# A change to a kernel

A Trainium2 kernel in raw Bass. Each change is traced through the code before it is run; then its result is given, and at the end why.

## The kernel

This version passes the check below. Parts that the changes do not touch are left out, as marked.

~~~python
from contextlib import ExitStack
import concourse.bass as bass
from concourse import mybir
ALU = mybir.AluOpType
ACT = mybir.ActivationFunctionType
F32 = mybir.dt.float32
BF16 = mybir.dt.bfloat16
I32 = mybir.dt.int32
U32 = mybir.dt.uint32
AX = mybir.AxisListType.X
P = 128
HEAD_GROUP = 4
# ... lines 13 to 36 left out
        before = self.start(kind, 1) - self.credit
# ... lines 38 to 51 left out
def attention_phase(nc, x, ctx, g_xattn, W, x1s, g_ffn, router_w, router_bias, turned, rows, keep, ffn, scratch, out):
    B, T, C = x.shape
    TC, CC = ctx.shape[1:]
    H, D = 16, C // 16
    E, N = router_w.shape[1], B * T
    KC, QT = C // P, T // P
    HU = H // KC
    ALLC = 3 * T + TC
    Q0, CQ0, K0, KC0 = 0, T, 2 * T, 3 * T
    COLS = (slice(Q0, CQ0), slice(CQ0, K0), slice(K0, KC0), slice(KC0, ALLC))
    STACK, MROWS = 6 * D, 3
    SCALE = 1.0 / D ** 0.5
    RING = 3
# ... lines 65 to 68 left out
    PT_SLOT = {n: i for i, n in enumerate(GROUP[2:])}
# ... lines 70 to 151 left out
    scr = nc.dram_tensor("qk_scratch", (KC, 3, P, ALLC), BF16, kind="Internal").ap()
    mscr = nc.dram_tensor("max_scratch", (KC, 2, 3, HU * T), BF16, kind="Internal").ap()
    with ExitStack() as st:
        def sb(name, shape, dt=F32):
            return st.enter_context(nc.sbuf_tensor(name, shape, dt))
        def sem(name):
            return st.enter_context(nc.semaphore(name))
        banks_s = [st.enter_context(nc.psum_tensor(f"scalar_bank{i}", [P, 512], F32)) for i in range(RING)]
        banks_v = [st.enter_context(nc.psum_tensor(f"vector_bank{i}", [P, 512], F32)) for i in range(RING)]
# ... lines 161 to 167 left out
        wp = sb("w_p", [P, KC, C])
# ... lines 169 to 171 left out
        bv = sb("bv", [P, KC, QT, P])
        bcv = sb("bcv", [P, C])
        bpg = sb("bpg", [P, C])
        gate = sb("gate", [P, 1])
# ... lines 176 to 178 left out
        half = sb("half", [P, QT])
# ... lines 180 to 187 left out
        q32 = sb("q32", [P, ALLC])
        parts = sb("parts", [P, 3, ALLC], BF16)
        stack_all = sb("stack", [P, KC, HU, ALLC], BF16)
        stack = [stack_all[:, c, :, :] for c in range(KC)]
        vst = sb("vst", [P, QT, KC, HU, 32])
        vcst = sb("vcst", [P, KC, HU // 2, 64])
# ... lines 194 to 198 left out
        ct_all = sb("ct", [P, 2, 2, 512])
        ct = [ct_all[:, g, :, :] for g in range(2)]
        usum_all = sb("usum", [P, 4, T])
        usum = {(w, g): usum_all[:, 2 * g + i, :] for i, w in enumerate(("x", "s")) for g in range(2)}
# ... lines 203 to 207 left out
        xn2 = [sb(f"xn2{i}", [P, QT, ROW]) for i in range(2)]
# ... lines 209 to 211 left out
        before, ones = sb("before", [P, P], BF16), sb("ones", [P, P], BF16)
# ... lines 213 to 223 left out
        slot = sb("slot", [P, 2 * QT], U32)
# ... lines 225 to 247 left out
        h_ready = sem("h_ready")
# ... lines 249 to 263 left out
        stack_in = [[sem(f"stack_in{c}{pair}") for pair in range(HU // 2)] for c in range(KC)]
# ... lines 265 to 278 left out
        memory = dict(weights=stack_all[:, :, :, :].rearrange("p c h a -> p (c h a)").bitcast(F32),
                      gathered=pt[0][:, :, :].rearrange("p a b -> p (a b)"),
                      computed=pt[1][:, :, :].rearrange("p a b -> p (a b)"),
                      ident=ident, running=running, banks_x=banks_s[0:2], bank_table=banks_s[2],
                      banks_gu=[banks_v[(RANKS + n) % RING] for n in range(RING)], banks_y=[pv_self, pv_cross])
        experts = ExpertStage(nc, st, ffn, scratch, keep, N, memory)
        flat_parts = parts[:, :, :].rearrange("p s t -> p (s t)").bitcast(F32)
        memory = dict(inputs=[flat.rearrange("p (k t) -> p k t", k=KC) for flat in (
                          xt[:, :, :].rearrange("p t c -> p (t c)"), xn[:, :, :].rearrange("p t c -> p (t c)"),
                          xnT[:, :, :].rearrange("p k t -> p (k t)"), flat_parts[:, 0:KC * T])],
                      sums=[y[:, :, :, :].rearrange("p t h d -> p t (h d)"),
                            yT[:, :, :].rearrange("p k t -> p (k t)").rearrange("p (t c) -> p t c", c=C), xr[:, :, :],
                            xT2[:, :, :].rearrange("p k t -> p (k t)").rearrange("p (t c) -> p t c", c=C)],
                      hidden=usum_all, tanh=wv[:, :, :].rearrange("p k c -> p (k c)"),
                      raw=bv[:, :, :, :].rearrange("p k t c -> p (k t c)"), conv=flat_parts[:, QT * C:],
                      dense=wq_all[:, :, :, :, :].rearrange("p n k c d -> p (n k c d)"),
# ... lines 295 to 301 stand in the diff
            if "pro" not in skip:
                body("pro", 0)
            body("first", 0)
            for b in range(1, B - 1):
                body("mid", b)
            body("last", B - 1)
            body("post", B)
        @block.sync
        def _(sp):
# ... lines 311 to 317 left out
            def first_fills():
                rows = scr[0].rearrange("s (d h) t -> (s d) h t", h=HU)
                by_column = scr[0].rearrange("s p t -> p s t")
                def query_side(heads, done):
                    at = 0
                    for n in (3, 2, 1):
                        sp.dma_start(stack[0][at:at + n * D, heads, 0:K0], rows[0:n * D, heads, 0:K0]).then_inc(done, 16)
                        at += n * D
                def key_side(heads, done):
                    at = 0
                    for first, n in ((0, 2), (0, 2), (0, 1), (2, 1)):
                        sp.dma_start(stack[0][at:at + n * D, heads, K0:ALLC],
                                     rows[first * D:(first + n) * D, heads, K0:ALLC]).then_inc(done, 16)
# ... lines 331 to 343 left out
            def write_parts(kind, b, c):
                sp.wait_ge(split_done, SPLIT.upto(kind, b, c))
                if kind != "pro":
                    for pair in range(HU // 2):
                        if stack_count(pair, b + 1) > 0:
                            sp.wait_ge(stack_in[c][pair], stack_count(pair, b + 1))
                sp.dma_start(scr[c].rearrange("s p t -> p s t"), parts[:, :, :]).then_inc(scr_written, 16)
            def read_stack(kind, b, c, pair, width=2):
# ... lines 352 to 357 left out
                rows = scr[c].rearrange("s (d h) t -> (s d) h t", h=HU)
                at = 0
# ... lines 360 to 363 left out
                at = 0
# ... lines 365 to 400 left out
            def body(kind, b):
                prev, cur, nxt = PARTS[kind]
                if cur:
                    max_rows(kind, b, 0, 1)
                if kind == "last":
                    sp.wait_ge(vector_drained, VU.upto(kind, b, ("v", 1)))
                    sp.wait_ge(xn_ready, B + 1)
                    sp.wait_ge(scr_written, 16 * KC * B)
                    sp.wait_ge(turned_saved, 16 * combine.AHEAD)
                    combine.load_weights(sp)
                    for n in range(combine.AHEAD):
                        combine.load_xT(sp, n)
                if kind == "pro":
                    first_fills()
                elif nxt:
                    write_parts(kind, b, 0)
                    for pair in (0, 1):
                        read_stack(kind, b, 0, pair)
                if kind == "post":
                    sp.wait_ge(vector_drained, VU.upto(kind, b, ("wp", QT - 1)))
                    sp.dma_start(x1s[b - 1].rearrange("(p t) c -> p t c", t=QT), xr[:, :, :]).then_inc(x1_stored, 16)
                    sp.wait_ge(vector_drained, VU.upto(kind, b, ("rT", QT - 1)))
                    sp.dma_start(turned[b - 1], xT2[:, :, :].rearrange("p k t -> p (k t)")).then_inc(turned_saved, 16)
                if cur:
                    max_rows(kind, b, 1, 0)
                if nxt and cur:
                    for pair in range(2, HU // 2):
                        read_stack(kind, b, 0, pair)
                if cur:
                    max_rows(kind, b, 1, 1)
                if kind == "last":
                    sp.wait_ge(scalar_filled, SU.upto(kind, b, ("st", 0, NST - 1)))
                    experts.load_weights(sp, 0)
                    sp.wait_ge(scalar_filled, SU.upto(kind, b, ("st", 1, len(GROUP) - 1)))
                    experts.load_weights(sp, 1)
                if nxt:
                    write_parts(kind, b, 1)
                if kind == "pro":
                    read_stack(kind, b, 1, 0, width=HEAD_GROUP)
                    max_rows(kind, b, 0, 0)
                    read_stack(kind, b, 1, 2, width=HEAD_GROUP)
                elif nxt:
                    for pair in range(HU // 2):
                        if pair == 2:
                            max_rows(kind, b, 0, 0)
                        read_stack(kind, b, 1, pair)
# ... lines 447 to 465 left out
        def _(pool):
# ... lines 467 to 520 left out
            def scatter(n, i):
# ... lines 522 to 540 left out
                src = xn2[1 - own_rows if i >= QT and n == B else own_rows]
# ... lines 542 to 544 left out
            def split_max(kind, b, c, g):
# ... lines 546 to 553 left out
                src = nmax[c][:, :, HEAD_GROUP * g:HEAD_GROUP * (g + 1), :].rearrange("p q h s -> p q (h s)")
# ... lines 555 to 563 left out
            def mask_group(kind, b, c, g):
                for k, name in enumerate(GROUP):
# ... lines 566 to 574 left out
                    else:
                        step = {"B": 3 * P, "C": 2 * P}[name[0]]
# ... lines 577 to 585 left out
            def low_parts(kind, b, c):
                pool.wait_ge(m_ready, 4 * SPLIT.upto(kind, b, c))
                pool.tensor_tensor(parts[:, 2, :], q32[:, :], parts[:, 1, :], ALU.subtract).then_inc(split_done, 1)
            def body(kind, b):
# ... lines 590 to 633 left out
                    mask_group(kind, b, 1, 1)
            body("pro", 0)
            pool.wait_ge(setup_vec, 7)
            pool.wait_ge(y_added, 4)
            pool.wait_ge(route_vec, 5)
            over_batches(pool, body, skip=("pro",))
# ... lines 640 to 646 stand in the diff
                act.wait_ge(weights_in, 16 * NW)
                act.activation(gate[:, :], gate[:, :], ACT.Tanh).then_inc(gate_ready, 1)
                act.wait_ge(route_loaded, 16 * ROUTE_LOADS)
                act.activation(gate2[:, :], gate2[:, :], ACT.Tanh).then_inc(gate2_ready, 1)
            def bank(kind, name):
                return banks_s[SU.slot(kind, name, RING)]
            def transposed(kind, b):
                for t in range(QT):
                    act.wait_ge(scalar_filled, SU.upto(kind, b, ("xT", t)))
                    ps = bank(kind, ("xT", t))
                    if t == QT - 1:
                        act.activation(ctxT[:, :], ps[:, KC * P:(KC + 1) * P], ACT.Copy)
                    src = ps[:, 0:KC * P].rearrange("p (k t) -> p k t", k=KC)
                    act.activation(xnT[:, :, t * P:(t + 1) * P], src, ACT.Copy).then_inc(scalar_drained, 1)
            def projected(kind, b, c):
# ... lines 662 to 664 left out
                for i, cols in enumerate(COLS):
# ... lines 666 to 678 left out
                    act.activation(parts[:, 0, cols], q32[:, cols], ACT.Copy).then_inc(h_ready, 1)
                    if i in (1, 2):
                        middle_part(kind, b, c, i - 1)
            def middle_part(kind, b, c, i):
                act.wait_ge(r_ready, 4 * SPLIT.upto(kind, b, c) - 3 + i)
                act.activation(parts[:, 1, COLS[i]], q32[:, COLS[i]], ACT.Copy).then_inc(m_ready, 1)
            def unnormalised(kind, b, w, c, g):
# ... lines 686 to 692 left out
                act.activation(usum[w, g][:, :], (pv_cross if w == "x" else pv_self)[:, :], ACT.Copy).then_inc(pv_drained, 1)
# ... lines 694 to 720 left out
            def body(kind, b):
                prev, cur, nxt = PARTS[kind]
                for c in range(KC):
                    if nxt and c == 0:
                        transposed(kind, b)
                        if cur:
                            next_rows(kind, b)
                    if kind == "pro" and c == 0:
                        act.wait_ge(setup_vec, 6)
                    if nxt:
                        projected(kind, b, c)
                    for k in range(NST if cur else 0):
                        exponentials(kind, b, c, k)
                        if nxt and k < 2:
                            middle_part(kind, b, c, 2 + k)
                        if prev:
                            finished_rows(kind, b, c, k)
                        if (c, k) == ROUTE_EXP and prev:
                            route_exp(b)
                        if c == 1 and k == 3:
                            unnormalised(kind, b, "x", 0, 1)
                        if c == 1 and k == 8:
                            unnormalised(kind, b, "s", 0, 1)
                        if k == 18:
                            unnormalised(kind, b, "x", c, 0)
                    if cur:
                        unnormalised(kind, b, "s", c, 0)
                        if c == 1:
                            unnormalised(kind, b, "x", 1, 1)
                            unnormalised(kind, b, "s", 1, 1)
                    elif nxt:
                        for i in (2, 3):
                            middle_part(kind, b, c, i)
                        if c == 0:
                            gates()
                    elif c == 0:
                        combine.scalar_setup(act)
                        combine.tanh(act, 0)
                    else:
                        route_exp(b)
                        act.wait_ge(xn2_ready, B)
                        act.wait_ge(scattered, 16 * 2 * QT * (B - 1))
                        act.activation(xn2[B % 2][:, :, 0:C], xn2[(B - 1) % 2][:, :, 0:C], ACT.Copy).then_inc(twin_ready, 1)
# ... lines 764 to 768 left out
        def _(dve):
# ... lines 770 to 1037 left out
            def body(kind, b):
                prev, cur, nxt = PARTS[kind]
                if cur:
                    values(kind, b, 1)
                    cross_values(kind, b, 1)
                if kind == "pro":
                    for t in range(QT):
                        ln_stats(1, t)
                    ln_aggregate(1)
                if prev:
                    for w in ("x", "s"):
                        normalise(kind, b, 1, 1, w)
                if kind == "pro":
                    for t in range(QT):
                        ln_apply(1, t)
                    weights_placed()
                for c in range(KC):
                    for i in range(4):
                        if i < 3 and (cur if c == 0 else nxt) and kind != "pro":
                            maxima(kind, b, 1 - c, (2 * i, 2 * i + 1))
                        if nxt:
                            subtract_part(kind, b, c, i)
                        if kind == "pro" and i > 0:
                            low_part(kind, b, c, i - 1)
                    if kind == "pro":
                        low_part(kind, b, c, 3)
                        if c == 0:
                            rest_placed()
                            next_rows()
                        else:
                            maxima(kind, b, 0, range(SM_PRE))
                    for k in range(NST):
                        beside(kind, b, c, k)
                    if cur:
                        for w in ("x", "s"):
                            normalise(kind, b, c, 0, w)
# ... lines 1074 to 1320 left out
            def body(kind, b):
                prev, cur, nxt = PARTS[kind]
                if cur:
                    value_products(kind, b, 1)
                    cross_value_products(kind, b, 1)
                if nxt:
                    transpose_inputs(kind, b)
                if prev:
                    for w in ("x", "s"):
                        transpose_sums(kind, b, 1, 1, w)
                if kind == "pro":
                    weights_placed()
                if nxt:
                    pe.wait_ge(scalar_drained, SU.upto(kind, b, ("xT", QT - 1)))
                for c in range(KC):
                    for i in range(4):
                        if nxt:
                            projections(kind, b, c, (i,))
                        if (c, i) == (1, 0) and cur and nxt:
                            transpose_sums(kind, b, 0, 0, "s")
                        if i < 3 and (cur if c == 0 else nxt) and kind != "pro":
                            for k in (2 * i, 2 * i + 1):
                                max_unit(kind, b, 1 - c, k)
                    if kind == "pro" and c == 1:
                        rest_placed()
                        for k in range(SM_PRE):
                            max_unit(kind, b, 0, k)
                    main(kind, b, c)
# ... lines 1349 to 1357 left out
LANES = 8
ROW = 264
# ... lines 1360 to 1367 left out
class ExpertStage:
    RING = 3
    XLANES = 12
    GU_LAG, DOWN_LAG = 2, 4
    def __init__(self, nc, st, W, sc, keep, N, memory):
        ER, C, I = W["expert_gate_w"].shape
        KC, RING = C // P, self.RING
        NT = expert_tiles(N, ER)
        NB = (NT + P - 1) // P
        self.W, self.memory, self.keep = W, memory, keep
        self.N, self.ER, self.E, self.C, self.I, self.KC, self.NT, self.NB = N, ER, ER + 1, C, I, KC, NT, NB
        self.NSTEPS = NT + self.DOWN_LAG
        self.rows = sc["rows"]
        self.SPARE = ER * bucket(N)
        E = ER + 1
        def sb(name, shape, dt=F32):
            return st.enter_context(nc.sbuf_tensor(name, shape, dt))
        def sem(name):
            return st.enter_context(nc.semaphore(name))
        def carve(region, *sizes):
            out, at = [], 0
# ... lines 1389 to 1393 left out
        self.flat = memory["weights"]
        weights = self.flat[:, 0:ER * self.ALLW].rearrange("p (e w) -> p e w", e=ER)
# ... lines 1396 to 1399 left out
        self.xT = [v.rearrange("p (k t) -> p k t", k=KC) for v in views[:RING]]
# ... lines 1401 to 1424 left out
        self.gu_filled, self.silu_ready, self.h_ready = sem("cgu_filled"), sem("silu_ready"), sem("ch_ready")
# ... lines 1426 to 1439 left out
    def write_tails(self, sp, experts):
        sp.wait_ge(self.tails_ready, 1)
        for e in experts:
            row = sp.value_load(self.tails_i[0:1, e:e + 1], min_val=0, max_val=self.SPARE - P)
            sp.dma_start(self.rows[bass.ds(row, P), :], self.tail[:, e:e + ROW]).then_inc(self.tails_in, 16)
# ... lines 1445 to 1449 left out
    def sync(self, sp, between):
        sp.wait_ge(self.tails_in, 16 * self.NTAILS)
        for i in range(self.NT):
# ... lines 1453 to 1455 left out
                sp.wait_ge(self.y_saved[j % LANES], 16 * (j // LANES + 1))
            row = self.first_row if i == 0 else self.row_of(sp, i)
            sp.dma_start(self.xg[r], self.rows[bass.ds(row, P), :]).then_inc(self.x_in[r], 16)
            between(sp, i)
    def gpsimd_setup(self, pool):
# ... lines 1461 to 1468 stand in the diff
            pool.sem_inc(self.passed, 1)
            pool.indirect_dma_start(
                out=self.rows[:, :],
                out_offset=bass.IndirectOffsetOnAxis(ap=self.xg[r][:, self.C:self.C + 1].bitcast(U32), axis=0),
                in_=self.yo[i % LANES], in_offset=None).then_inc(self.y_saved[i % LANES], 16)
    def scalar(self, act):
        RING, NT, GU_LAG = self.RING, self.NT, self.GU_LAG
        psX, psGU = self.memory["banks_x"], self.memory["banks_gu"]
        for j in range(NT + GU_LAG):
            if j < NT:
# ... lines 1479 to 1481 left out
                act.activation(self.xT[j % RING].rearrange("p k t -> p (k t)"), psX[j % 2][:, 0:self.C],
                               ACT.Copy).then_inc(self.xT_drained, 1)
            i = j - GU_LAG
            if 0 <= i < NT:
                act.wait_ge(self.gu_filled, i + 1)
                if i >= RING:
                    act.wait_ge(self.h_ready, i - RING + 1)
                act.activation(self.sg[i % RING], psGU[i % RING][:, 0:P], ACT.Silu).then_inc(self.silu_ready, 1)
    def vector_tails(self, dve):
        dve.tensor_copy(self.tails_i[:, :], self.memory["running"][:, :]).then_inc(self.tails_ready, 1)
    def vector_table(self, dve):
# ... lines 1493 to 1497 left out
        E, ER, NB, NT = self.E, self.ER, self.NB, self.NT
# ... lines 1499 to 1511 left out
        src = 0
        for d in (1, 2, 4, 8):
            dve.tensor_copy(ends[1 - src][:, 0:d], ends[src][:, 0:d])
            link(dve.tensor_tensor(ends[1 - src][:, d:E], ends[src][:, d:E], ends[src][:, 0:E - d], ALU.add))
            src = 1 - src
# ... lines 1517 to 1530 left out
    def vector_turned(self, dve):
        NB, NT, turned = self.NB, self.NT, self.memory["bank_table"]
# ... lines 1533 to 1535 left out
    def stage(self, dve, i):
        at = dve.value_load(self.table[0:1, i:i + 1], min_val=0, max_val=(self.ER - 1) * self.ALLW)
# ... lines 1538 to 1548 left out
    def vector(self, dve):
        RING, NT, GU_LAG, DOWN_LAG = self.RING, self.NT, self.GU_LAG, self.DOWN_LAG
# ... lines 1551 to 1573 left out
    def tensor(self, pe, hidden_ready):
        RING, NT, KC, C = self.RING, self.NT, self.KC, self.C
        psX, psGU, psY = self.memory["banks_x"], self.memory["banks_gu"], self.memory["banks_y"]
        ident, flat = self.memory["ident"], self.flat
# ... lines 1578 to 1581 left out
        at = down_rows(0)
        for j in range(self.NSTEPS):
# ... lines 1584 to 1591 left out
            if 0 <= i < NT:
# ... lines 1593 to 1596 left out
                if i >= RING:
                    pe.wait_ge(self.h_ready, i - RING + 1)
                pe.wait_ge(self.weights_staged, i + 1)
                for m in range(2):
                    for c in range(KC):
                        last = pe.matmul(psGU[q][:, m * P:(m + 1) * P], self.staged[q][:, c, m, :], self.xT[q][:, c, :],
# ... lines 1603 to 1605 left out
            if 0 <= i < NT:
                pe.wait_ge(self.h_ready, i + 1)
                if i >= 2:
                    pe.wait_ge(self.y_drained, i - 1)
                pe.matmul(psY[i % 2][:, 0:C], self.hT[i % RING], flat[:, bass.ds(at + KC * 2 * self.I, C)], start=True,
                          stop=True).then_inc(self.y_filled, 1)
                if i + 1 < NT:
# ... lines 1613 to 1641 stand in the diff
        self.loaded, self.conv_ready = sem("d_loaded"), sem("d_conv_ready")
        self.pe_setup = sem("d_pe_setup")
        self.x1_in = [sem(f"d_x1_in{i}") for i in range(4)]
        self.xT_in = [sem(f"d_xT_in{i}") for i in range(4)]
        self.got_in = [sem(f"got_in{i}") for i in range(4)]
        self.saved = [sem(f"d_saved{i}") for i in range(4)]
# ... lines 1648 to 1675 stand in the diff
        for r in range(LANES):
            sp.wait_ge(self.experts.y_saved[r], 16 * ((NT - r + LANES - 1) // LANES))
# ... lines 1678 to 1700 stand in the diff
        act.wait_ge(self.pe_setup, 1)
# ... lines 1702 to 1713 stand in the diff
        self.experts.write_tails(act, range(12, self.experts.ER))
# ... lines 1715 to 1739 stand in the diff
        dve.tensor_tensor(h, h, psU[:, :], ALU.mult).then_inc(self.h_ready, 1)
    def scale_down(self, dve):
# ... lines 1742 to 1783 stand in the diff
            for a in range(self.TAPS):
# ... lines 1785 to 1835 stand in the diff
    B, T, C = x.shape
    N, QT, E = B * T, T // P, router_w.shape[1]
    attention = dict(Wk=Wk, bk=bk, Wq=Wq, bq=bq, Wv=Wv, bv=bv, Wck=Wck, bck=bck, Wcq=Wcq, bcq=bcq, Wcv=Wcv, bcv=bcv,
                     Wp=Wp, bp=bp)
    ffn = dict(router_w=router_w, router_bias=router_bias, expert_gate_w=expert_gate_w, expert_up_w=expert_up_w,
               expert_down_w=expert_down_w, conv_w=conv_w, shared_up_w=shared_up_w, shared_down_w=shared_down_w)
    def dram(name, shape, dt=F32):
        return nc.dram_tensor(name, shape, dt, kind="Internal").ap()
    x1 = dram("x1", (B, T, C))
    scratch = dict(
        turned=dram("turned_rows", (B, P, C // P * T)),
        rows=dram("rows", (first_unused(N, E - 1) + (E - 1 + LANES) * P, ROW)))
    with ExitStack() as st:
        keep = dict(weight=st.enter_context(nc.sbuf_tensor("keep_weight", [P, B * 2, QT], F32)),
                    starts=st.enter_context(nc.sbuf_tensor("keep_starts", [P, E], F32)))
        attention_phase(nc, x, ctx_512, g_xattn, attention, x1, g_ffn, router_w, router_bias, scratch["turned"],
                        scratch["rows"], keep, ffn, scratch, out)
# ... lines 1853 to 1868 left out
    for i, (shape, dtype) in enumerate(_OUTS):
# ... lines 1870 to 1874 left out
~~~

## The check

Each version is built for the chip and then run in the instruction-level simulator with its race detector on. The run must end, and the outputs must be finite and agree with the reference within bounds. A version can fail by a data race, a semaphore race, a deadlock, NaN or inf, wrong values, a read of memory that it has not written, or a refusal by the build. The simulator fills memory that was never written with NaN and refuses most reads of bytes that still belong to an earlier tile.

## Change 1, to the kernel above

~~~diff
--- before.py
+++ after.py
@@ -295,7 +295,16 @@
                       got=[pt[g][:, :, :].rearrange("p a b -> p (a b)") for g in range(2)], ident=ident, gate=gate2,
                       banks_t=banks_s[0:2], banks_d=[pv_self, pv_cross],
                       hole_banks=[(pv_self, pv_cross), (banks_v[(RANKS + 1) % RING], banks_v[(RANKS + 2) % RING])],
-                      loop_banks=[(banks_v[0], banks_v[1]), (banks_v[2], banks_s[2])])
+                      loop_banks=[(banks_v[0], banks_v[1], banks_s[0]), (banks_v[2], banks_s[1], banks_s[2])],
+                      late_rows=stack_all[:, :, :, :].rearrange("p c h a -> p (c h a)").bitcast(F32),
+                      more_inputs=[flat[:, 0:KC * T].rearrange("p (k t) -> p k t", k=KC) for flat in (
+                          q32, xn2[0][:, :, :].rearrange("p t c -> p (t c)"), xn2[1][:, :, :].rearrange("p t c -> p (t c)"),
+                          bv[:, :, :, :].rearrange("p k t c -> p (k t c)"))],
+                      half_sums=wp[:, :, :].rearrange("p k (m i) -> p m k i", m=2),
+                      pair=flat_parts[:, QT * C + 3 * C:QT * C + 3 * C + T],
+                      raw_gate=vcst[:, :, :, :].rearrange("p c h d -> p (c h d)"),
+                      mixed=[vst[:, :, :, :, :].rearrange("p t c h d -> p (t c h d)"),
+                             ct_all[:, :, :, :].rearrange("p g j t -> p (g j t)")])
         combine = CombineStage(nc, st, x1s, ffn, scratch, keep, out, experts, memory)
         block = st.enter_context(nc.Block())
         def over_batches(eng, body, skip=()):
@@ -640,7 +649,9 @@
             for i in range(2 * QT):
                 scatter(B, i)
             pool.wait_ge(experts.yo_padded, 1)
-            experts.gpsimd(pool)
+            combine.gpsimd_setup(pool)
+            experts.gpsimd(pool, combine.early_mixes)
+            combine.gpsimd(pool)
         @block.scalar
         def _(act):
             def gates():
@@ -1461,8 +1472,9 @@
         pool.iota(self.num_i[:, :], pattern=[[P, self.NB]], base=0, channel_multiplier=1).then_inc(self.pool_setup, 1)
         pool.iota(self.jump[:, :], pattern=[[0, self.E]], base=bucket(self.N), channel_multiplier=0,
                   allow_small_or_imprecise_dtypes=True).then_inc(self.pool_setup, 1)
-    def gpsimd(self, pool):
+    def gpsimd(self, pool, between):
         for i in range(self.NT):
+            between(pool, i)
             r = i % self.XLANES
             pool.wait_ge(self.x_in[r], 16 * (i // self.XLANES + 1))
             pool.wait_ge(self.y_drained, i + 1)
@@ -1613,29 +1625,38 @@
                     at = down_rows(i + 1)
 class CombineStage:
     AHEAD = 4
+    BY_POOL = 2
     def __init__(self, nc, st, x1s, W, sc, keep, out, experts, memory):
         B, T, C = out.shape
         QT, KC = T // P, C // P
         I = W["shared_up_w"].shape[1]
         TAPS = W["conv_w"].shape[2]
         PAD = TAPS - 1
+        assert TAPS == 3 and T % 2 == 0
         self.x1s, self.W, self.keep, self.out, self.experts = x1s, W, keep, out, experts
         self.rows_turned = sc["turned"]
         R0 = first_result(B * T, experts.ER)
         self.results = sc["rows"][R0:R0 + 2 * B * T, :].rearrange("(b p m) w -> b p m w", p=P, m=2 * QT)
         self.B, self.T, self.C, self.QT, self.KC, self.I, self.TAPS, self.PAD = B, T, C, QT, KC, I, TAPS, PAD
-        def sb(name, shape, dt=F32):
-            return st.enter_context(nc.sbuf_tensor(name, shape, dt))
         def sem(name):
             return st.enter_context(nc.semaphore(name))
         self.psT, self.psD = memory["banks_t"], memory["banks_d"]
         self.hole_banks, self.loop_banks = memory["hole_banks"], memory["loop_banks"]
-        self.at, self.xT = memory["sums"], memory["inputs"]
-        self.th, self.h = memory["tanh"], [memory["hidden"][:, i, :] for i in range(self.AHEAD)]
+        rows = memory["late_rows"]
+        self.at = memory["sums"] + [rows[:, i * QT * C:(i + 1) * QT * C].rearrange("p (t c) -> p t c", c=C) for i in range(B - 4)]
+        self.xT = [(memory["inputs"] + memory["inputs"] + memory["more_inputs"] + memory["inputs"])[n] for n in range(B)]
+        at = (B - 4) * QT * C
+        self.th, self.h = memory["tanh"], [memory["hidden"][:, i, :] for i in range(self.AHEAD)] + [rows[:, at:at + T]]
         self.conv_raw = memory["raw"][:, 0:C * TAPS].rearrange("p (c a) -> p c a", a=TAPS)
         self.conv = memory["conv"][:, 0:KC * TAPS * I].rearrange("p (k a i) -> p k a i", k=KC, a=TAPS)
-        self.up = memory["dense"][:, 0:KC * I].rearrange("p (k i) -> p k i", k=KC)
-        self.down = memory["dense"][:, KC * I:KC * I + C]
+        dense, at = memory["dense"], KC * I + C
+        self.up = dense[:, 0:KC * I].rearrange("p (k i) -> p k i", k=KC)
+        self.down = dense[:, KC * I:at]
+        self.minus = dense[:, at:at + KC * I].rearrange("p (k i) -> p k i", k=KC)
+        self.half_sums = memory["half_sums"]
+        self.spread = dense[:, at + KC * I:at + KC * I + T].rearrange("p (e u) -> p e u", e=2)
+        self.raw_gate, self.pair = memory["raw_gate"], memory["pair"]
+        self.mixed_rows = [m.rearrange("p (q k t) -> p q k t", q=2, k=KC) for m in memory["mixed"]]
         self.got = [memory["got"][i // 2][:, i % 2 * 2 * QT * C:(i % 2 + 1) * 2 * QT * C]
                     .rearrange("p (m t c) -> p m t c", m=2, t=QT) for i in range(4)]
         self.ident, self.gate = memory["ident"], memory["gate"]
@@ -1648,28 +1669,34 @@
         self.g_filled, self.u_filled, self.tanh_ready = sem("d_g"), sem("d_u"), sem("tanh_ready")
         self.silu_ready, self.h_ready = sem("silu_gate"), sem("d_h_ready")
         self.down_filled, self.term_added, self.down_added = sem("down_filled"), sem("term_added"), sem("down_added")
-        self.weighed = sem("weighed")
+        self.weighed, self.pool_added = sem("weighed"), sem("pool_added")
+        self.conv_step, self.mixed = sem("conv_step"), sem("mixed")
+        self.pair_out, self.spread_step, self.gate_made = sem("pair_out"), sem("spread_step"), sem("gate_made")
         self.NL = 3
         self.ADDED0 = 2
-    def landed(self, b, r):
-        return 4 * (b - r) + 16
+    def landed(self, n):
+        return 16 * (n // 4 + 1)
     def load_weights(self, sp):
         sp.dma_start(self.conv_raw, self.W["conv_w"]).then_inc(self.loaded, 16)
         sp.dma_start(self.up, self.W["shared_up_w"].rearrange("(k p) i -> p k i", p=P)).then_inc(self.loaded, 16)
         sp.dma_start(self.down, self.W["shared_down_w"]).then_inc(self.loaded, 16)
-    def load_xT(self, sp, b):
-        sp.dma_start(self.xT[b % 4].rearrange("p k t -> p (k t)"), self.rows_turned[b]).then_inc(self.xT_in[b % 4], 16)
+    def load_xT(self, sp, n):
+        sp.dma_start(self.xT[n].rearrange("p k t -> p (k t)"), self.rows_turned[n]).then_inc(self.xT_in[n % 4], 16)
     def load_x1(self, sp, b):
-        sp.dma_start(self.at[b % 4], self.x1s[b].rearrange("(p t) c -> p t c", t=self.QT)).then_inc(self.x1_in[b % 4], 16)
+        sp.dma_start(self.at[b], self.x1s[b].rearrange("(p t) c -> p t c", t=self.QT)).then_inc(self.x1_in[b % 4], 16)
     def load_got(self, sp, b):
         sp.dma_start(self.got[b % 4].rearrange("p m t c -> p (m t) c"), self.results[b][:, :, 0:self.C]).then_inc(self.got_in[b % 4], 16)
     def early_loads(self, sp, i):
         n, rest = divmod(i - 16, 4)
         if rest == 0 and 0 <= n < 4:
             self.load_x1(sp, n)
-        elif rest == 0 and 4 <= n < 8:
-            sp.wait_ge(self.g_filled, n - 3)
-            sp.wait_ge(self.u_filled, n - 3)
+        elif rest == 0 and 4 <= n < 12:
+            if n < 8:
+                sp.wait_ge(self.g_filled, n - 3)
+                sp.wait_ge(self.u_filled, n - 3)
+            if n == 11:
+                sp.wait_ge(self.pe_setup, 1)
+            sp.wait_ge(self.xT_in[n % 4], self.landed(n - 4))
             self.load_xT(sp, n)
     def sync(self, sp):
         B, NT = self.B, self.experts.NT
@@ -1678,23 +1705,22 @@
         for b in range(4):
             self.load_got(sp, b)
         for b in range(B):
-            if b + 8 < B:
-                sp.wait_ge(self.u_filled, b + 5)
-                self.load_xT(sp, b + 8)
+            if 2 <= b < 6:
+                sp.wait_ge(self.u_filled, b + 3)
+                sp.wait_ge(self.xT_in[(b + 10) % 4], self.landed(b + 6))
+                self.load_xT(sp, b + 10)
+            if b < B - self.BY_POOL:
+                sp.wait_ge(self.term_added, 2 * b + 2)
             if b + 4 < B:
-                sp.wait_ge(self.term_added, 2 * b + 2)
                 self.load_got(sp, b + 4)
+                self.load_x1(sp, b + 4)
             out = self.out[b].rearrange("(t p) c -> p t c", p=P)
-            sp.wait_ge(self.term_added, 2 * b + 2)
             if b < B - 1:
                 sp.wait_ge(self.down_added, self.ADDED0 + 2 * b + 2)
-                sp.dma_start(out, self.at[b % 4]).then_inc(self.saved[b % 4], 16)
+                sp.dma_start(out, self.at[b]).then_inc(self.saved[b % 4], 16)
             for i in range(2 if b == B - 1 else 0):
                 sp.wait_ge(self.down_added, self.ADDED0 + 2 * b + i + 1)
-                sp.dma_start(out[:, 2 * i:2 * i + 2, :], self.at[b % 4][:, 2 * i:2 * i + 2, :]).then_inc(self.saved[b % 4], 16)
-            if b >= 1 and b + 3 < B:
-                sp.wait_ge(self.saved[(b - 1) % 4], 16 * ((b - 1) // 4 + 1))
-                self.load_x1(sp, b + 3)
+                sp.dma_start(out[:, 2 * i:2 * i + 2, :], self.at[b][:, 2 * i:2 * i + 2, :]).then_inc(self.saved[b % 4], 16)
         for r in range(4):
             sp.wait_ge(self.saved[r], 16 * (B // 4 + (r == (B - 1) % 4)))
     def scalar_setup(self, act):
@@ -1702,12 +1728,22 @@
         for k in range(self.KC):
             act.activation(self.conv[:, k, :, :].rearrange("p a i -> p (a i)"), self.psT[k][:, 0:self.TAPS * self.I],
                            ACT.Copy).then_inc(self.conv_ready, 1)
+    def take_pair(self, act, n):
+        k = n - self.AHEAD
+        act.wait_ge(self.g_filled, n + 1)
+        if k > 0:
+            act.wait_ge(self.spread_step, k)
+        act.activation(self.pair, self.loop_banks[n % 2][1][:, :], ACT.Copy).then_inc(self.pair_out, 1)
     def tanh(self, act, n):
         if n >= 1:
             act.wait_ge(self.silu_ready, n)
-        act.wait_ge(self.g_filled, n + 1)
-        psG = (self.hole_banks if n < self.AHEAD else self.loop_banks)[n % 2][0]
-        act.activation(self.th, psG[:, :], ACT.Tanh, scale=0.5).then_inc(self.tanh_ready, 1)
+        if n < self.AHEAD:
+            act.wait_ge(self.g_filled, n + 1)
+            src = self.hole_banks[n % 2][0][:, :]
+        else:
+            act.wait_ge(self.gate_made, n - self.AHEAD + 1)
+            src = self.raw_gate
+        act.activation(self.th, src, ACT.Tanh, scale=0.5).then_inc(self.tanh_ready, 1)
     def scalar_hole(self, act):
         self.experts.write_tails(act, range(9, 12))
         self.tanh(act, 1)
@@ -1715,25 +1751,81 @@
         for n in range(2, self.AHEAD):
             self.tanh(act, n)
     def weigh(self, act, b):
-        r = b % 4
-        act.wait_ge(self.got_in[r], self.landed(b, r))
+        act.wait_ge(self.got_in[b % 4], self.landed(b))
         for m in range(2):
             for t in range(self.QT):
-                rows = self.got[r][:, m, t, :]
+                rows = self.got[b % 4][:, m, t, :]
                 last = act.activation(rows, rows, ACT.Copy, scale=self.keep["weight"][:, 2 * b + m, t:t + 1])
         last.then_inc(self.weighed, 1)
     def scalar(self, act):
-        AHEAD = self.AHEAD
-        beside = {AHEAD: (0,), AHEAD + 1: (1, 2), AHEAD + 2: (3,), AHEAD + 3: (4, 5), AHEAD + 4: (6, 7), self.B - 1: (self.B - 2, self.B - 1)}
-        for n in range(AHEAD, self.B):
+        AHEAD, B = self.AHEAD, self.B
+        beside = {AHEAD: (), AHEAD + 1: (0, 1), AHEAD + 2: (2, 3), AHEAD + 3: (4,), B - 1: (B - 4, B - 3, B - 2, B - 1)}
+        for n in range(AHEAD, B):
+            self.take_pair(act, n)
             self.tanh(act, n)
-            for b in beside.get(n, (n - 1,)):
+            for b in beside.get(n, (n - 3,)):
                 self.weigh(act, b)
-    def gated(self, dve, n, banks, slot):
-        psG, psU = banks
-        h = self.h[slot]
+    def gpsimd_setup(self, pool):
+        sums, minus, conv = self.half_sums, self.minus, self.conv
+        pool.wait_ge(self.conv_ready, self.KC)
+        pool.tensor_scalar(minus, conv[:, :, 0, :], -1.0, None, ALU.mult)
+        pool.tensor_tensor(sums[:, 0, :, :], conv[:, :, 0, :], conv[:, :, 2, :], ALU.add).then_inc(self.conv_step, 1)
+        pool.wait_ge(self.conv_step, 1)
+        pool.tensor_tensor(sums[:, 1, :, :], sums[:, 0, :, :], conv[:, :, 1, :], ALU.subtract).then_inc(self.conv_step, 1)
+        pool.wait_ge(self.conv_step, 2)
+        pool.tensor_tensor(sums[:, 0, :, :], sums[:, 0, :, :], conv[:, :, 1, :], ALU.add).then_inc(self.conv_step, 1)
+        pool.wait_ge(self.conv_step, 3)
+        pool.tensor_scalar(sums[:, :, :, :], sums[:, :, :, :], 0.5, None, ALU.mult).then_inc(self.conv_step, 1)
+    MIX_STEPS = 5
+    def mix(self, pool, n, step):
+        T, x, m = self.T, self.xT[n], self.mixed_rows[n % 2]
+        even, odd = (x.rearrange("p k (u e) -> p k u e", e=2)[:, :, :, e] for e in range(2))
+        if step == 0:
+            pool.wait_ge(self.xT_in[n % 4], self.landed(n))
+            if n >= self.AHEAD + 2:
+                pool.wait_ge(self.g_filled, n - 1)
+            pool.tensor_tensor(m[:, 0, :, 2:T], x[:, :, 2:T], x[:, :, 0:T - 2], ALU.subtract)
+        elif step == 1:
+            pool.tensor_copy(m[:, 0, :, 0:2], x[:, :, 0:2])
+        elif step == 2:
+            pool.tensor_tensor(m[:, 1, :, 1:T // 2], even[:, :, 1:T // 2], odd[:, :, 0:T // 2 - 1], ALU.add)
+        elif step == 3:
+            pool.tensor_tensor(m[:, 1, :, T // 2 + 1:T], even[:, :, 1:T // 2], odd[:, :, 0:T // 2 - 1], ALU.subtract)
+        else:
+            pool.tensor_copy(m[:, 1, :, 0], x[:, :, 0])
+            pool.tensor_copy(m[:, 1, :, T // 2], x[:, :, 0]).then_inc(self.mixed, 1)
+    def early_mixes(self, pool, i):
+        k, rest = divmod(i - 72, 4)
+        if rest == 0 and 0 <= k < 2 * self.MIX_STEPS:
+            self.mix(pool, self.AHEAD + k // self.MIX_STEPS, k % self.MIX_STEPS)
+    def gpsimd(self, pool):
+        for n in range(self.AHEAD + 2, self.B):
+            for step in range(self.MIX_STEPS):
+                self.mix(pool, n, step)
+        for k in range(self.BY_POOL):
+            b = self.B - self.BY_POOL + k
+            pool.wait_ge(self.x1_in[b % 4], self.landed(b))
+            pool.wait_ge(self.weighed, b + 1)
+            for m in range(2):
+                pool.tensor_tensor(self.at[b][:, :, :], self.at[b][:, :, :], self.got[b % 4][:, m, :, :],
+                                   ALU.add).then_inc(self.pool_added, 1)
+                pool.wait_ge(self.pool_added, 2 * k + m + 1)
+    def spread_gate(self, dve, n):
+        psG = self.loop_banks[n % 2][0]
+        k = n - self.AHEAD
+        dve.wait_ge(self.pair_out, k + 1)
+        half = self.T // 2
+        dve.tensor_tensor(self.spread[:, 0, :], self.pair[:, 0:half], self.pair[:, half:], ALU.add)
+        dve.tensor_tensor(self.spread[:, 1, :], self.pair[:, 0:half], self.pair[:, half:], ALU.subtract).then_inc(self.spread_step, 1)
+        dve.wait_ge(self.spread_step, k + 1)
+        if k > 0:
+            dve.wait_ge(self.tanh_ready, n)
+        dve.tensor_tensor(self.raw_gate.rearrange("p (u e) -> p e u", e=2), psG[:, :].rearrange("p (e u) -> p e u", e=2),
+                          self.spread, ALU.add).then_inc(self.gate_made, 1)
+    def gated(self, dve, n, gate, psU):
+        h = self.h[n % len(self.h)]
         dve.wait_ge(self.tanh_ready, n + 1)
-        dve.scalar_tensor_tensor(out=h, in0=self.th, scalar=1.0, in1=psG[:, :],
+        dve.scalar_tensor_tensor(out=h, in0=self.th, scalar=1.0, in1=gate,
                                  op0=ALU.add, op1=ALU.mult).then_inc(self.silu_ready, 1)
         dve.wait_ge(self.silu_ready, n + 1)
         dve.wait_ge(self.u_filled, n + 1)
@@ -1742,42 +1834,41 @@
         dve.wait_ge(self.loaded, 16 * self.NL)
         dve.tensor_scalar(self.down, self.down, self.gate[:, 0:1], 0.5, ALU.mult, ALU.mult).then_inc(self.down_added, self.ADDED0)
     def vector_hole(self, dve, n):
-        self.gated(dve, n, self.hole_banks[n % 2], n)
+        psG, psU = self.hole_banks[n % 2]
+        self.gated(dve, n, psG[:, :], psU)
     def vector(self, dve):
-        QT = self.QT
-        def terms(b, r, added=False):
-            dve.wait_ge(self.x1_in[r], self.landed(b, r))
+        B, AHEAD = self.B, self.AHEAD
+        def terms(b, added=False):
+            dve.wait_ge(self.x1_in[b % 4], self.landed(b))
             dve.wait_ge(self.weighed, b + 1)
             if added:
                 dve.wait_ge(self.down_added, self.ADDED0 + 2 * b + 2)
             for m in range(2):
-                dve.tensor_tensor(self.at[r][:, :, :], self.at[r][:, :, :], self.got[r][:, m, :, :],
+                dve.tensor_tensor(self.at[b][:, :, :], self.at[b][:, :, :], self.got[b % 4][:, m, :, :],
                                   ALU.add).then_inc(self.term_added, 1)
                 dve.wait_ge(self.term_added, 2 * b + m + 1)
-        def last_product(b, r, ahead):
-            dve.wait_ge(self.x1_in[r], self.landed(b, r))
+        def last_product(b):
+            dve.wait_ge(self.x1_in[b % 4], self.landed(b))
+            if b >= B - self.BY_POOL:
+                dve.wait_ge(self.pool_added, 2 * (b - B + self.BY_POOL) + 2)
             for i in range(2):
                 dve.wait_ge(self.down_filled, 2 * b + i + 1)
-                d = self.at[r][:, 2 * i:2 * i + 2, :].rearrange("p t c -> p (t c)")
+                d = self.at[b][:, 2 * i:2 * i + 2, :].rearrange("p t c -> p (t c)")
                 dve.tensor_tensor(d, self.psD[i][:, :], d, ALU.add).then_inc(self.down_added, 1)
-            if ahead:
-                self.gated(dve, b + self.AHEAD, self.loop_banks[r % 2], r)
-        for b in range(3):
-            last_product(b, b, True)
-            terms(b, b, added=True)
-        terms(3, 3)
-        last_product(3, 3, True)
-        for b in (4, 5):
-            terms(b, b % 4)
-        with dve.Fori(0, (self.B - 2 * self.AHEAD) // 4) as i:
-            for r in range(4):
-                b = 4 * i + r + 4
-                last_product(b, r, True)
-                terms(b + 2, (r + 2) % 4)
-        for b in range(self.B - self.AHEAD, self.B):
-            last_product(b, b % 4, False)
-            if b + 2 < self.B:
-                terms(b + 2, (b + 2) % 4)
+        def gated(n):
+            self.gated(dve, n, self.raw_gate, self.loop_banks[n % 2][2])
+        between = {0: (), 1: (0,), 2: (1,), 3: (2, 3)}
+        for b in range(B - AHEAD):
+            n = b + AHEAD
+            self.spread_gate(dve, n)
+            for i in between.get(b, (b,)):
+                terms(i, added=i < 3)
+            gated(n)
+            last_product(b)
+        for b in range(B - AHEAD, B):
+            if b < B - self.BY_POOL:
+                terms(b)
+            last_product(b)
     def conv_turned(self, pe):
         pe.wait_ge(self.loaded, 16 * self.NL)
         for k in range(self.KC):
@@ -1785,51 +1876,61 @@
                 last = pe.transpose(self.psT[k][:, a * self.I:(a + 1) * self.I],
                                     self.conv_raw[:, k * P:(k + 1) * P, a], self.ident[:, :])
         last.then_inc(self.pe_setup, 1)
-    def gate_products(self, pe, n, r, psG):
-        KC, TAPS, T, PAD, xT = self.KC, self.TAPS, self.T, self.PAD, self.xT[r]
-        pe.wait_ge(self.xT_in[r], self.landed(n, r))
+    def hole_gate(self, pe, n):
+        KC, TAPS, T, PAD, xT, psG = self.KC, self.TAPS, self.T, self.PAD, self.xT[n], self.hole_banks[n % 2][0]
+        if n >= 2:
+            pe.wait_ge(self.h_ready, n - 1)
+        pe.wait_ge(self.xT_in[n % 4], self.landed(n))
         for a in reversed(range(TAPS)):
             late = PAD - a
             for k in range(KC):
                 last = pe.matmul(psG[:, late:], self.conv[:, k, a, :], xT[:, k, 0:T - late], start=(a == TAPS - 1 and k == 0),
                                  stop=(a == 0 and k == KC - 1), skip_group_check=True)
         last.then_inc(self.g_filled, 1)
-    def up_products(self, pe, n, r, psU):
-        KC, xT = self.KC, self.xT[r]
+    def up_products(self, pe, n, psU):
+        KC, xT = self.KC, self.xT[n]
         for k in range(KC):
             last = pe.matmul(psU[:, :], self.up[:, k, :], xT[:, k, :], start=(k == 0), stop=(k == KC - 1))
         last.then_inc(self.u_filled, 1)
-    def hole_gate(self, pe, n):
-        if n >= 2:
-            pe.wait_ge(self.h_ready, n - 1)
-        self.gate_products(pe, n, n, self.hole_banks[n % 2][0])
     def hole_up(self, pe, n):
-        pe.wait_ge(self.xT_in[n], 16)
-        self.up_products(pe, n, n, self.hole_banks[n % 2][1])
+        pe.wait_ge(self.xT_in[n % 4], self.landed(n))
+        self.up_products(pe, n, self.hole_banks[n % 2][1])
+    def gate_products(self, pe, n):
+        KC, half = self.KC, self.T // 2
+        psG, psS, _ = self.loop_banks[n % 2]
+        m = self.mixed_rows[n % 2]
+        steps = m[:, 0, :, :].rearrange("p k (u e) -> p k u e", e=2)
+        pe.wait_ge(self.mixed, n - self.AHEAD + 1)
+        for ps, weights, rows in ((psS[:, 0:half], self.half_sums[:, 0, :, :], m[:, 1, :, 0:half]),
+                                  (psS[:, half:], self.half_sums[:, 1, :, :], m[:, 1, :, half:]),
+                                  (psG[:, 0:half], self.minus, steps[:, :, :, 0]),
+                                  (psG[:, half:], self.conv[:, :, 2, :], steps[:, :, :, 1])):
+            for k in range(KC):
+                last = pe.matmul(ps, weights[:, k, :], rows[:, k, :], start=(k == 0), stop=(k == KC - 1), skip_group_check=True)
+        last.then_inc(self.g_filled, 1)
     def tensor(self, pe):
-        C, NT = self.C, self.experts.NT
-        def down(b, r):
+        B, C, NT, AHEAD = self.B, self.C, self.experts.NT, self.AHEAD
+        def down(b):
             pe.wait_ge(self.h_ready, b + 1)
             pe.wait_ge(self.down_added, self.ADDED0 + 2 * b)
             for i in range(2):
                 for t in range(2):
-                    last = pe.matmul(self.psD[i][:, t * C:(t + 1) * C], self.h[r][:, (2 * i + t) * P:(2 * i + t + 1) * P],
+                    last = pe.matmul(self.psD[i][:, t * C:(t + 1) * C], self.h[b % len(self.h)][:, (2 * i + t) * P:(2 * i + t + 1) * P],
                                      self.down, start=True, stop=True)
                 last.then_inc(self.down_filled, 1)
-        def body(b, r):
-            n = b + self.AHEAD
-            pe.wait_ge(self.h_ready, n - 1)
-            self.gate_products(pe, n, r, self.loop_banks[r % 2][0])
-            self.up_products(pe, n, r, self.loop_banks[r % 2][1])
-            down(b, r)
         pe.wait_ge(self.experts.xT_drained, NT)
         pe.wait_ge(self.experts.h_ready, NT)
         pe.wait_ge(self.experts.y_drained, NT)
-        with pe.Fori(0, (self.B - self.AHEAD) // 4) as i:
-            for r in range(4):
-                body(4 * i + r, r)
-        for b in range(self.B - self.AHEAD, self.B):
-            down(b, b % 4)
+        pe.wait_ge(self.conv_step, 4)
+        for b in range(B - AHEAD):
+            n = b + AHEAD
+            pe.wait_ge(self.h_ready, n - 1)
+            self.gate_products(pe, n)
+            pe.wait_ge(self.xT_in[n % 4], self.landed(n))
+            self.up_products(pe, n, self.loop_banks[n % 2][2])
+            down(b)
+        for b in range(B - AHEAD, B):
+            down(b)
 def flamingo_gated_block(nc, x, ctx_512, g_xattn, g_ffn, Wk, bk, Wq, bq, Wv, bv, Wck, bck, Wcq, bcq, Wcv, bcv, Wp, bp,
                          router_w, router_bias, expert_gate_w, expert_up_w, expert_down_w, conv_w, shared_up_w,
                          shared_down_w, out):
~~~

### Trace

1. Hunks in order.
 - Memory dict: `loop_banks` become triples. New views lie over `stack_all`, `q32`, `xn2`, `bv`, `wp`, `flat_parts`, `vcst`, `vst` and `ct_all`.
 - Pool tail: `gpsimd_setup`, `experts.gpsimd(pool, combine.early_mixes)`, `combine.gpsimd`.
 - Expert `gpsimd`: calls `between` first on each trip.
 - Combine `__init__`: sixteen `at`, sixteen `xT`, five `h`; `minus`, `spread`, `mixed_rows`; six semaphores.
 - Loads and `sync`: xT 8..11 early, xT 12..15 at b=2..5, x1 to its own slot.
 - ACT: `take_pair`, a new `tanh` source, a new `weigh` order.
 - Pool: conv sums, mixes, terms for the last two batches.
 - DVE: `spread_gate`, unrolled loop. PE: new gate products, unrolled loop.

2. Sizes. `ROW = 264` and KC give C=256, KC=2. Row halves `2 * i:2 * i + 2` give QT=4, T=512. The sixteen-entry list and loads up to `b + 10` give B=16; conv at 3*C floats gives I=128. HU=8.
 - `vst` is 4*2*8*32 = 2048 floats and `ct_all` is 2*2*512 = 2048; a mix needs 2*2*512 = 2048.
 - `vcst` is 2*4*64 = 512 = T.
 - `flat_parts` is 1.5*(1536+TC) ≥ 2304; `pair` ends at 1024+768+512 = 2304.
 - `stack_all` is 8*(1536+TC) = 12288+8*TC. Twelve `at` rows take 12288 and the fifth `h` 512, which needs TC ≥ 64; TC is set by the inputs and not printed.
 - `dense` must hold 512+256+512 = 1280. `wq_all`'s line is left out; three 512-float matrices would suffice.

3. Arithmetic: does the factored convolution equal the old one? With e=x[2u] and o=x[2u-1], psS holds (c0+c1+c2)/2·(e+o) and (c0-c1+c2)/2·(e-o). Their sum is (c0+c2)e+c1·o; their difference is c1·e+(c0+c2)o. Even psG adds -c0(x[2u]-x[2u-2]), leaving c0x[2u-2]+c1·o+c2·e. Odd psG adds c2(x[2u+1]-x[2u-1]), leaving c0·o+c1·e+c2x[2u+1]. Both match. Columns 0,1 of plane 0 and columns 0,256 of plane 1 are filled by the copies, so every mixed element is written.

4. Weight setup. Could Pool overwrite `wp` before PE's last projection? It comes after `scatter(B, i)`, whose rows follow from that projection through routing. In-place chaining: sums0=c0+c2 (step 1), sums1=sums0-c1 after wait 1, sums0+=c1 after wait 2, scaling after wait 3. PE waits `conv_step, 4`. All Pool operands are SBUF, and each core reads only its own partitions.

5. xT reuse. Early n=4..7 keep the g/u waits. n=8..10 use `q32` and the two `xn2`; n=11 uses `bv`, guarded by `pe_setup` because the raw conv is read from it. Old `xn2` contents feed the scatters, and the experts' row loads on this queue need those scatters complete; the exact wait is in left-out lines. n=12 at b=2 waits `u_filled, 5`, which means up_products(4) is done; mix(4) preceded it through `mixed`. n=15 waits 8 and reuses xT 7. Each load also waits `landed(n-4)`, so on one semaphore 32 cannot be reached from load 8's increments.

6. x1 and got. load_x1(4) overwrites expert weights, after all `y_saved` counts, hence after PE's down matmuls. Its `x1_in[0]` increment follows `term_added, 2`, and terms(0) already waited 16. load_got(4) follows the same wait, so got[0] is not being read.

7. Gate path, n=4: mixed 1 → PE g_filled 5 → ACT pair, pair_out 1 → DVE spread, spread_step 1 → raw_gate, gate_made 1 → tanh, tanh_ready 5 → gated, h_ready 5. n=5: take_pair waits spread_step 1, which protects `pair`; raw_gate waits tanh_ready 5. `th` is protected by `silu_ready, n`. Last, n=15: pair_out 12, spread_step 12, gate_made 12; counts agree.

8. PSUM. Can PE refill a triple too soon? gate_products(n) waits `h_ready, n - 1`, so gated(n-2) has finished; its psG, psS and psU reads came earlier. Entry waits `xT_drained`, `h_ready`, `y_drained` at NT free banks_s[0:2] and banks_v. ACT on psS, DVE on psG and PE on psU are separate banks. In psS the second start clears only the bits of a finished group; the Trainium skill's PSUM page says data stay.

9. h ring of five. gated(n) writes h[n%5], last read by down(n-5). DVE's preceding trip ran last_product(n-5), which waited its `down_filled`. That closes h, including h[4], which lies over a part of `stack_all` that PE has left.

10. Deadlock by hand.
 - DVE b=0 takes no terms; last_product(0) gets down(0).
 - b=1: terms(0) needs weighed 1, given by ACT at n=5 after gate_made 2, which DVE gave before terms.
 - b=3: terms 2,3 need weighed 4, from n=6.
 - b=4: weighed 5 from n=7, with got 4 loaded after term_added 2.
 - Middle b=8: weighed 9 from n=11, got 8 loaded after terms(4).
 - Last b=11: weighed 12 from n=14. ACT n=15 then weighs 12..15; got 15 needs term_added 24 from terms(11), which does not depend on it.
 - SP b=2 waits u_filled 5, long before n=12 is needed.
 No cycle appears.

11. Early mixes fire at i=72..108. mix(4) needs xT 4, issued by SP at i=32; mix(5) needs i=36. Pool past i=71 implies SP passed both. From n=6, `g_filled, n - 1` frees the mixed buffer. All ten steps require NT>108; at B*T=8192 tokens in two-way routing the tiles number at least 128.

12. Last two batches. Pool adds got into at[14], at[15] after x1 64 and weighed 15,16; last_product waits pool_added 2 and 4. DVE terms skip these and SP skips `term_added` for them. For b=0..2 terms follow the product with `down_added`; b=3 reverses this, ordered by term_added. Stores wait on both.

13. New names: `half_sums`, `minus`, `raw_gate`, `pair` and `spread` are all written before reading. The removed `sb` helper has no printed user left. `gated` callers all pass the four new arguments.

14. No fault was reached. The riskiest access is the DMA of xT 12..15 over buffers both Pool and PE read; `sp.wait_ge(self.u_filled, b + 3)` closes it. Residual doubt lies in the unseen width of `wq_all`, the unprinted TC and the unseen scatter wait. The forecast is a pass.

Verdict before the run: it passes the check (chance of passing: 79 in 100).

### Result

The version passed the check. It also gave the right result on a Trainium2 chip.

## Why change 1 passed

A near version failed with a data race:

~~~text
RaceCondition: Single-core race (core 0)
WRITE(usum) without proper synchronization with prior op READ(usum) which is PE instruction #8392, but this WRITE is only synchronized with PE instructions through #8389.
Prior Instruction I-35886 :  PE Matmult wait:S[down_added]>=2 out=[dt.float32@pv_self_set:[[512, 128], [1, 256]]] in=[dt.float32@w_qk_set+256:[[1536, 128], [1, 256]], dt.float32@usum_set:[[2048, 128], [1, 128]]] start_tensor_calc=True stop_tensor_calc=True tile_size=(128, 128) tile_position=(0, 0) 
[cut]
~~~

From that version to this one:

~~~diff
--- before.py
+++ after.py
@@ -1646,5 +1646,6 @@
         self.at = memory["sums"] + [rows[:, i * QT * C:(i + 1) * QT * C].rearrange("p (t c) -> p t c", c=C) for i in range(B - 4)]
         self.xT = [(memory["inputs"] + memory["inputs"] + memory["more_inputs"] + memory["inputs"])[n] for n in range(B)]
-        self.th, self.h = memory["tanh"], [memory["hidden"][:, i, :] for i in range(self.AHEAD)]
+        at = (B - 4) * QT * C
+        self.th, self.h = memory["tanh"], [memory["hidden"][:, i, :] for i in range(self.AHEAD)] + [rows[:, at:at + T]]
         self.conv_raw = memory["raw"][:, 0:C * TAPS].rearrange("p (c a) -> p c a", a=TAPS)
         self.conv = memory["conv"][:, 0:KC * TAPS * I].rearrange("p (k a i) -> p k a i", k=KC, a=TAPS)
@@ -1822,6 +1823,6 @@
         dve.tensor_tensor(self.raw_gate.rearrange("p (u e) -> p e u", e=2), psG[:, :].rearrange("p (e u) -> p e u", e=2),
                           self.spread, ALU.add).then_inc(self.gate_made, 1)
-    def gated(self, dve, n, gate, psU, slot):
-        h = self.h[slot]
+    def gated(self, dve, n, gate, psU):
+        h = self.h[n % len(self.h)]
         dve.wait_ge(self.tanh_ready, n + 1)
         dve.scalar_tensor_tensor(out=h, in0=self.th, scalar=1.0, in1=gate,
@@ -1835,5 +1836,5 @@
     def vector_hole(self, dve, n):
         psG, psU = self.hole_banks[n % 2]
-        self.gated(dve, n, psG[:, :], psU, n)
+        self.gated(dve, n, psG[:, :], psU)
     def vector(self, dve):
         B, AHEAD = self.B, self.AHEAD
@@ -1856,5 +1857,5 @@
                 dve.tensor_tensor(d, self.psD[i][:, :], d, ALU.add).then_inc(self.down_added, 1)
         def gated(n):
-            self.gated(dve, n, self.raw_gate, self.loop_banks[n % 2][2], n % AHEAD)
+            self.gated(dve, n, self.raw_gate, self.loop_banks[n % 2][2])
         between = {0: (), 1: (0,), 2: (1,), 3: (2, 3)}
         for b in range(B - AHEAD):
@@ -1915,5 +1916,5 @@
             for i in range(2):
                 for t in range(2):
-                    last = pe.matmul(self.psD[i][:, t * C:(t + 1) * C], self.h[b % AHEAD][:, (2 * i + t) * P:(2 * i + t + 1) * P],
+                    last = pe.matmul(self.psD[i][:, t * C:(t + 1) * C], self.h[b % len(self.h)][:, (2 * i + t) * P:(2 * i + t + 1) * P],
                                      self.down, start=True, stop=True)
                 last.then_inc(self.down_filled, 1)
~~~

The weakest place is the reuse of `h`. The rewritten DVE loop calls `gated(n)`, with n = b + 4, before `last_product(b)`, and only `last_product(b)` waits `down_filled` for the matmuls of `down(b)`. In the old order `last_product` came first, so a ring of four was safe there.

The near version kept four slots, `n % AHEAD` in `gated` and `b % AHEAD` in `down`. `gated(4)` then wrote `h[0]` while `down(0)` could still read it. The message fits: the read is `usum_set` without an offset, so `h[0]`, and it waits `S[down_added]>=2`, which is `ADDED0 + 2 * b` at b = 0. The message does not identify the writer. Likely it is the `scalar_tensor_tensor` of `gated(4)`: that write is ordered after the gate products through `pair_out`, `gate_made` and `tanh_ready`, but not after PE #8392.

The passing version appends `rows[:, at:at + T]` and indexes with `n % len(self.h)`, so there are five slots. `gated(n)` now overwrites the slot read by `down(n-5)`, and the previous DVE trip ran `last_product(n-5)`, which waited `down_filled` up to 2(n-5) + 2. `h[4]` is first used at n = 4. The rule comes from the code and the message: a slot that another engine reads may be rewritten only after a wait that covers its last reader.

The trace in hindsight. The forecast was right. Step 9 decided it: `gated(n)` writes `h[n%5]`, last read by `down(n-5)`, and the preceding trip's `last_product(n-5)` waited its `down_filled`. This is exactly what the near version lacked. No step in it fails.

Step 2 left the width of `wq_all` open. The message prints a row of 1536 for `w_qk_set`, which covers the 1280 needed and matches the three 512-float matrices supposed there. The pass settles TC and the scatter order of step 5 for this run only. Steps 2, 4 and 5 leaned on left-out lines.

To carry over. When a change moves a ring's write ahead of the step that waited for its last reader, recount the slots: the wait already passed must cover the reader of the slot being overwritten, and one slot more may be needed.
